# A change to a kernel

A Trainium2 kernel in Tile for eight cores. Each change is traced through the code before it is run; then its result is given, and at the end why.

## The inputs

From the reference program:

~~~python
kernel_name = 'mk_flamingo_gated_d1_seqx_r4_1186a5'
~~~

The reference program's inputs, by name, type and shape, before any split over the cores:

~~~text
x: bfloat16 [32, 256, 256]
ctx_2048: bfloat16 [32, 77, 512]
g_xattn: bfloat16 [1]
g_ffn: bfloat16 [1]
L0_xattn_Wq: bfloat16 [256, 1024]
L0_xattn_Wkv: bfloat16 [512, 2048]
L0_xattn_null_kv: bfloat16 [2, 64]
L0_xattn_Wout: bfloat16 [1024, 256]
L0_xattn_ln_scale: bfloat16 [256]
L0_xattn_ln_bias: bfloat16 [256]
L0_ffn_Wr: bfloat16 [256, 32]
L0_ffn_br: bfloat16 [32]
L0_ffn_Wg_s: bfloat16 [256, 128]
L0_ffn_bg_s: bfloat16 [128]
L0_ffn_Wu_s: bfloat16 [256, 128]
L0_ffn_bu_s: bfloat16 [128]
L0_ffn_Wd_s: bfloat16 [128, 256]
L0_ffn_bd_s: bfloat16 [256]
L0_ffn_Wg: bfloat16 [32, 256, 128]
L0_ffn_bg: bfloat16 [32, 128]
L0_ffn_Wu: bfloat16 [32, 256, 128]
L0_ffn_bu: bfloat16 [32, 128]
L0_ffn_Wd: bfloat16 [32, 128, 256]
L0_ffn_bd: bfloat16 [32, 256]
~~~

## The kernel

This version passes the check below.

~~~python
import concourse.bass as bass
import concourse.tile as tile
from concourse import mybir
from concourse.kernels.custom_comms.mesh import tile_mesh_allgather_device
BF = mybir.dt.bfloat16
F32 = mybir.dt.float32
ALU = mybir.AluOpType
ACTF = mybir.ActivationFunctionType
AX = mybir.AxisListType
def input_shard_spec():
    ax = ("core_a", "core_b", "hbm")
    return {"x": (ax, None, None), "ctx_2048": (ax, None, None)}
def kernel(tc, ins, outs):
    nc = tc.nc
    ins = {k: v[tuple(slice(None) for _ in v.shape)] for k, v in ins.items()}
    out = outs[0][:, :, :]
    NB, J = 4, 78
    with (
        tc.sbuf_pool(name="per", bufs=1) as per,
        tc.sbuf_pool(name="rot", bufs=2) as rot,
        tc.psum_pool(name="ps", bufs=1) as ps,
        tc.tile_pool(name="dr", bufs=1, space=bass.MemoryType.DRAM) as dr,
    ):
        pel = [None]
        def MM(*a, **k):
            r = nc.tensor.matmul(*a, **k)
            pel[0] = r.ins
            return r
        def TR(**k):
            r = nc.tensor.transpose(**k)
            pel[0] = r.ins
            return r
        class Rec:
            def __init__(self, eng):
                self.eng, self.ins = eng, None
            def __getattr__(self, name):
                f = getattr(self.eng, name)
                def run(*a, **k):
                    r = f(*a, **k)
                    self.ins = r.ins
                    return r
                return run
        dve = Rec(nc.vector)
        NBUF = {"w": 3, "a": 2, "x": 1, "y0": 1, "y1": 1}
        rings = {"w": [0, ["w"]], "a": [0, ["a", "y0", "a", "y1", "x"]]}
        marks = set()
        def P(ring, shape, dt, name):
            r = rings[ring]
            tag = r[1][r[0] % len(r[1])]
            r[0] += 1
            return ps.tile(shape, dt, tag=tag, bufs=NBUF[tag], name=name)
        def W(shape, dt=F32, name="w"):
            return P("w", shape, dt, name)
        def A(shape, dt=F32, name="a"):
            return P("a", shape, dt, name)
        cx = per.tile([77, 4, 512], BF, tag="cx", name="cx")
        cv = ins["ctx_2048"].rearrange("b m c -> m b c")
        nc.sync.dma_start(out=cx[:, :, 0:256], in_=cv[:, :, 0:256])
        nc.sync.dma_start(out=cx[:, :, 256:512], in_=cv[:, :, 256:512])
        nkt = per.tile([128, 1], BF, name="nkt")
        nkd = ins["L0_xattn_null_kv"].rearrange("t (d o) -> t d o", o=1)
        nc.scalar.dma_start(out=nkt[0:64, :], in_=nkd[0])
        nc.scalar.dma_start(out=nkt[64:128, :], in_=nkd[0])
        xs = per.tile([128, 8, 256], BF, name="xs")
        xv = ins["x"].rearrange("b (s p) d -> p (b s) d", p=128)
        wkv = per.tile([128, 4, 2048], BF, tag="wkv", name="wkv")
        wkv_d = ins["L0_xattn_Wkv"].rearrange("(k p) f -> p k f", p=128)
        nc.sync.dma_start(out=wkv[:, :, 0:256], in_=wkv_d[:, :, 0:256])
        nc.sync.dma_start(out=xs[:, 0:2], in_=xv[:, 0:2])
        nc.sync.dma_start(out=wkv[:, :, 256:512], in_=wkv_d[:, :, 256:512])
        nc.sync.dma_start(out=wkv[:, :, 512:1024], in_=wkv_d[:, :, 512:1024])
        nc.sync.dma_start(out=xs[:, 2:8], in_=xv[:, 2:8])
        wq = per.tile([128, 2, 1024], BF, name="wq")
        nc.sync.dma_start(out=wq[:], in_=ins["L0_xattn_Wq"].rearrange("(k p) f -> p k f", p=128))
        V = per.tile([J, NB, 16, 65], BF, name="V")
        nc.gpsimd.memset(V[:, :, :, 64:65], 1.0)
        nvd = ins["L0_xattn_null_kv"][1:2, :].unsqueeze(1).to_broadcast([1, 64, 64])
        nc.sync.dma_start(out=wkv[:, :, 1024:1536], in_=wkv_d[:, :, 1024:1536])
        nc.sync.dma_start(out=wkv[:, :, 1536:2048], in_=wkv_d[:, :, 1536:2048])
        nc.sync.dma_start(out=V[77:78, :, :, 0:64].rearrange("p b h d -> p (b h) d"), in_=nvd)
        wo = per.tile([128, 8, 256], BF, name="wo")
        nc.sync.dma_start(out=wo[:], in_=ins["L0_xattn_Wout"].rearrange("(k p) f -> p k f", p=128))
        gg = per.tile([128, 2], BF, name="gg")
        nc.sync.dma_start(out=gg[:, 0:1], in_=ins["g_xattn"].unsqueeze(0).to_broadcast([128, 1]))
        nc.sync.dma_start(out=gg[:, 1:2], in_=ins["g_ffn"].unsqueeze(0).to_broadcast([128, 1]))
        lsb = per.tile([128, 2, 256], BF, name="lsb")
        nc.sync.dma_start(out=lsb[:, 0, :], in_=ins["L0_xattn_ln_scale"].unsqueeze(0).to_broadcast([128, 256]))
        nc.sync.dma_start(out=lsb[:, 1, :], in_=ins["L0_xattn_ln_bias"].unsqueeze(0).to_broadcast([128, 256]))
        brb = per.tile([128, 32], BF, name="brb")
        nc.sync.dma_start(out=brb[:], in_=ins["L0_ffn_br"].unsqueeze(0).to_broadcast([128, 32]))
        wr = per.tile([128, 2, 32], BF, name="wr")
        nc.sync.dma_start(out=wr[:], in_=ins["L0_ffn_Wr"].rearrange("(p k) e -> p k e", k=2))
        bias_n = per.tile([66, 128], BF, name="bias_n")
        nc.sync.dma_start(out=bias_n[0:32, :], in_=ins["L0_ffn_bg"])
        nc.sync.dma_start(out=bias_n[32:33, :], in_=ins["L0_ffn_bg_s"].unsqueeze(0))
        nc.sync.dma_start(out=bias_n[33:65, :], in_=ins["L0_ffn_bu"])
        nc.sync.dma_start(out=bias_n[65:66, :], in_=ins["L0_ffn_bu_s"].unsqueeze(0))
        wg = per.tile([128, 33, 2, 128], BF, name="wg")
        wu = per.tile([128, 33, 2, 128], BF, name="wu")
        wd = per.tile([128, 33, 256], BF, name="wd")
        nc.sync.dma_start(out=wg[:, 32], in_=ins["L0_ffn_Wg_s"].rearrange("(p k) i -> p k i", k=2))
        nc.sync.dma_start(out=wu[:, 32], in_=ins["L0_ffn_Wu_s"].rearrange("(p k) i -> p k i", k=2))
        nc.sync.dma_start(out=wd[:, 32], in_=ins["L0_ffn_Wd_s"])
        bda = per.tile([33, 256], BF, name="bda")
        nc.sync.dma_start(out=bda[0:32, :], in_=ins["L0_ffn_bd"])
        nc.sync.dma_start(out=bda[32:33, :], in_=ins["L0_ffn_bd_s"].unsqueeze(0))
        for s in range(0, 32, 8):
            nc.sync.dma_start(out=wg[:, s:s + 8], in_=ins["L0_ffn_Wg"][s:s + 8].rearrange("e (p k) i -> p e k i", k=2))
            nc.sync.dma_start(out=wu[:, s:s + 8], in_=ins["L0_ffn_Wu"][s:s + 8].rearrange("e (p k) i -> p e k i", k=2))
            nc.sync.dma_start(out=wd[:, s:s + 8], in_=ins["L0_ffn_Wd"][s:s + 8].rearrange("e i h -> i e h"))
        zero = per.tile([128, 512], BF, name="zero")
        dve.memset(zero[:], 0.0)
        warm = W([128, 512], name="warm")
        for _ in range(8):
            MM(warm[:], lhsT=zero[:, 0:128], rhs=zero[:], start=True, stop=True)
        ident = per.tile([128, 128], BF, name="ident")
        dve.memset(ident[:], 0.0)
        nc.gpsimd.affine_select(out=ident[:], in_=ident[:], compare_op=ALU.not_equal, fill=1.0,
                                base=0, pattern=[[-1, 128]], channel_multiplier=1)
        mhalf = per.tile([128, 2], F32, name="mhalf")
        dve.memset(mhalf[:], -0.5)
        wT = per.tile([33, 1024], BF, name="wT")
        wdram = dr.tile([32, 1024], BF, name="wdram")
        xnT = per.tile([128, 2, 1024], BF, name="xnT")
        x1 = per.tile([128, 8, 256], F32, name="x1")
        cT = per.tile([128, 4, NB * 77], BF, name="cT")
        kT = per.tile([128, 8, NB, J], BF, name="kT")
        sel = per.tile([128, 8, J], BF, name="sel")
        mwide = per.tile([128, 8, 128], BF, name="mwide")
        bgu = per.tile([128, 66], F32, name="bgu")
        bgh = per.tile([128, 33], F32, name="bgh")
        tg = per.tile([128, 2], F32, name="tg")
        ls2 = per.tile([128, 256], F32, name="ls2")
        lb2 = per.tile([128, 256], F32, name="lb2")
        dve.memset(sel[:], 0.0)
        dve.memset(mwide[:], 0.0)
        dve.memset(wT[32:33, :], 1.0)
        def const1():
            for base in (0, -64):
                nc.gpsimd.affine_select(out=sel[:], in_=sel[:], compare_op=ALU.not_equal, fill=-1.0,
                                        base=base, pattern=[[-1, 8], [0, J]], channel_multiplier=1)
        def const2():
            nc.scalar.activation(out=tg[:], in_=gg[:], func=ACTF.Tanh)
            dve.tensor_scalar(out=ls2[:], in0=lsb[:, 0, :], scalar1=tg[:, 0:1], scalar2=None, op0=ALU.mult)
            dve.tensor_scalar(out=lb2[:], in0=lsb[:, 1, :], scalar1=tg[:, 0:1], scalar2=None, op0=ALU.mult)
        def biasT():
            pb = A([128, 66], BF, name="pb")
            TR(out=pb[:], in_=bias_n[:], identity=ident[0:66, 0:66])
            dve.tensor_copy(out=bgu[:], in_=pb[:])
            dve.tensor_scalar(out=bgh[:], in0=pb[:, 0:33], scalar1=0.5, scalar2=None, op0=ALU.mult)
        pows = [None]
        def ln_stats(src, n, eps, tag):
            st = rot.tile([128, n, 6], F32, tag=tag + "st", name="st")
            mv = rot.tile([128, n, 2], F32, tag=tag + "mv", name="mv", bufs=4)
            rs = rot.tile([128, n], F32, tag=tag + "rs", name="rs", bufs=4)
            for i, s in enumerate(src):
                dve.bn_stats(out=st[:, i, :], in_=s)
                dve.bn_aggr(out=mv[:, i, :], in_=st[:, i, :])
            nc.gpsimd.tensor_scalar(out=rs[:], in0=mv[:, :, 1], scalar1=float(eps), scalar2=None, op0=ALU.add)
            pows[0] = nc.gpsimd.tensor_tensor(out=rs[:], in0=rs[:], in1=mhalf[:, 0:n], op=ALU.pow)
            return mv, rs
        def ln1_stats(b):
            with tc.issue_after(dve.ins):
                ln1_stats_(b)
        def ln1_stats_(b):
            mv, rs = ln_stats([xs[:, 2 * b + i, :] for i in range(2)], 2, 1e-5, "l1")
            xn = rot.tile([128, 2, 256], BF, tag="xn", name="xn", bufs=4)
            for i in range(2):
                dve.tensor_scalar(out=xn[:, i, :], in0=xs[:, 2 * b + i, :], scalar1=mv[:, i, 0:1],
                                        scalar2=rs[:, i:i + 1], op0=ALU.subtract, op1=ALU.mult)
            xns[b] = xn
        xns = {}
        def ln1(b):
            xn = xns[b]
            pt = W([128, 2, 256], BF, name="pt")
            with tc.issue_after(pel[0]):
                for i in range(2):
                    for k in range(2):
                        TR(out=pt[:, k, i * 128:(i + 1) * 128], in_=xn[:, i, k * 128:(k + 1) * 128],
                           identity=ident[:])
            dve.tensor_copy(out=xnT[:, :, b * 256:(b + 1) * 256], in_=pt[:])
        def ctxT():
            dve.tensor_copy(out=kT[:, :, :, 77], in_=nkt[:].unsqueeze(2).to_broadcast([128, 8, NB]))
            for kk in range(2):
                pc = W([128, 2, NB, 78], BF, name="pc")
                for k in range(2):
                    for b in range(NB):
                        c0 = (2 * kk + k) * 128
                        TR(out=pc[:, k, b, 0:77], in_=cx[:, b, c0:c0 + 128], identity=ident[0:77, 0:77])
                nc.scalar.copy(out=cT[:, 2 * kk:2 * kk + 2].rearrange("p k (b j) -> p (k b) j", j=77),
                               in_=pc[:, :, :, 0:77].rearrange("p k b j -> p (k b) j"))
        def kproj(m):
            pk = W([128, NB, 77], name="pk")
            for k in range(4):
                mm = MM(pk[:].rearrange("p b j -> p (b j)"), lhsT=wkv[:, k, m * 128:(m + 1) * 128],
                                 rhs=cT[:, k], start=k == 0, stop=k == 3)
            nc.scalar.copy(out=kT[:, m, :, 0:77], in_=pk[:])
            return mm
        def vproj0(hh):
            pv = W([77, 512], name="pv")
            for k in range(4):
                MM(pv[:], lhsT=cT[:, k, 0:77], rhs=wkv[:, k, 1024 + hh * 512:1024 + (hh + 1) * 512],
                                 start=k == 0, stop=k == 3)
            nc.scalar.copy(out=V[0:77, 0, hh * 8:(hh + 1) * 8, 0:64], in_=pv[:].rearrange("p (h d) -> p h d", h=8))
        def vproj(c, hh):
            r0, nr = c * 128, (128, 103)[c]
            pv = W([128, 512], name="pv")
            for k in range(4):
                MM(pv[0:nr, :], lhsT=cT[:, k, 77 + r0:77 + r0 + nr],
                                 rhs=wkv[:, k, 1024 + hh * 512:1024 + (hh + 1) * 512], start=k == 0, stop=k == 3)
            vs = rot.tile([128, 512], BF, tag="vs", name="vs")
            nc.scalar.copy(out=vs[0:nr, :], in_=pv[0:nr, :])
            for b in range(1, 4):
                lo, hi = max(r0, (b - 1) * 77), min(r0 + nr, b * 77)
                if lo < hi:
                    nc.sync.dma_start(out=V[lo - (b - 1) * 77:hi - (b - 1) * 77, b, hh * 8:(hh + 1) * 8, 0:64],
                                      in_=vs[lo - r0:hi - r0, :].rearrange("p (h d) -> p h d", h=8))
        qTs = {}
        def qproj(b, j):
            if j == 0:
                qTs[b] = rot.tile([128, 8, 256], BF, tag="qT", name="qT", bufs=3)
            pq = A([128, 2, 256], name="pq")
            for i in range(2):
                m = 2 * j + i
                for k in range(2):
                    MM(pq[:, i, :], lhsT=wq[:, k, m * 128:(m + 1) * 128],
                                     rhs=xnT[:, k, b * 256:(b + 1) * 256], start=k == 0, stop=k == 1)
            nc.scalar.mul(out=qTs[b][:, 2 * j:2 * j + 2, :], in_=pq[:], mul=0.125)
        def attn(b):
            for j in range(4):
                qproj(b, j)
                yield
            qT = qTs[b]
            mT = rot.tile([128, 256], BF, tag="mT", name="mT")
            for tt in range(2):
                t = 2 * b + tt
                for q in range(2):
                    ss = [A([128, 4, J], name="s%d" % o) for o in range(2)]
                    for i in range(4):
                        p = 4 * q + i
                        for o in range(2):
                            MM(ss[o][:, i, :], lhsT=qT[64 * o:64 * o + 64, p, tt * 128:(tt + 1) * 128],
                                             rhs=kT[64 * o:64 * o + 64, p, b, :], start=True, stop=True)
                    for o in range(2):
                        dve.reduce_max(out=mwide[:, t, 64 * o + 4 * q:64 * o + 4 * q + 4], in_=ss[o][:], axis=AX.X)
                    yield
            pm = A([128, 256], BF, name="pm")
            with tc.issue_after(pel[0]):
                for tt in range(2):
                    TR(out=pm[:, tt * 128:(tt + 1) * 128], in_=mwide[:, 2 * b + tt, :], identity=ident[:])
            dve.tensor_copy(out=mT[:], in_=pm[:])
            yield
            eT = rot.tile([J, 8, 2, 256], BF, tag="eT", name="eT")
            for q in range(4):
                ss = [A([J, 512], name="sT%d" % o) for o in range(2)]
                for i in range(2):
                    p = 2 * q + i
                    for o in range(2):
                        MM(ss[o][:, i * 256:(i + 1) * 256], lhsT=kT[64 * o:64 * o + 64, p, b, :],
                                         rhs=qT[64 * o:64 * o + 64, p, :], start=True, stop=False)
                    for o in range(2):
                        MM(ss[o][:, i * 256:(i + 1) * 256], lhsT=sel[64 * o:64 * o + 64, p, :],
                                         rhs=mT[64 * o:64 * o + 64, :], start=False, stop=True)
                for o in range(2):
                    act_chain(nc.scalar.activation, out=eT[:, 2 * q:2 * q + 2, o, :],
                              in_=ss[o][:].rearrange("p (i t) -> p i t", i=2), func=ACTF.Exp)
            marks.add(b)
            yield
            obs = []
            with tc.issue_after(pows[0].ins):
                for t in (2 * b, 2 * b + 1):
                    nc.gpsimd.tensor_tensor(out=x1[:, t, :], in0=xs[:, t, :], in1=lb2[:], op=ALU.add)
            for tt in range(2):
                ob = rot.tile([128, 16, 64], BF, tag="ob", name="ob")
                obs.append(ob)
                for h0, g in ((0, 6), (6, 6), (12, 4)):
                    po = A([128, g, 65], name="po")
                    for i in range(g):
                        h = h0 + i
                        MM(po[:, i, :], lhsT=eT[:, h // 2, h % 2, tt * 128:(tt + 1) * 128],
                                         rhs=V[:, b, h, :], start=True, stop=True)
                    rr = rot.tile([128, g], F32, tag="rr%d" % g, name="rr")
                    dve.reciprocal(out=rr[:], in_=po[:, :, 64])
                    dve.tensor_tensor(out=ob[:, h0:h0 + g, :], in0=po[:, :, 0:64],
                                            in1=rr[:].unsqueeze(2).to_broadcast([128, g, 64]), op=ALU.mult)
                    yield
            oTs = []
            for tt in range(2):
                pt = A([128, 8, 128], BF, name="pt2")
                obf = obs[tt][:].rearrange("p h d -> p (h d)")
                for k in range(8):
                    TR(out=pt[:, k, :], in_=obf[:, k * 128:(k + 1) * 128], identity=ident[:])
                oT = rot.tile([128, 8, 128], BF, tag="oT", name="oT")
                nc.scalar.copy(out=oT[:], in_=pt[:])
                oTs.append(oT)
                yield
            x2 = rot.tile([128, 2, 256], BF, tag="x2", name="x2")
            for tt in range(2):
                t = 2 * b + tt
                px = A([128, 256], name="px")
                for k in range(8):
                    MM(px[:], lhsT=oTs[tt][:, k, :], rhs=wo[:, k, :], start=k == 0, stop=k == 7)
                mv, rs = ln_stats([px[:]], 1, 1e-6, "lo")
                tmp = rot.tile([128, 256], F32, tag="tmp", name="tmp")
                dve.scalar_tensor_tensor(out=tmp[:], in0=px[:], scalar=mv[:, 0, 0:1], in1=ls2[:],
                                               op0=ALU.subtract, op1=ALU.mult)
                dve.scalar_tensor_tensor(out=x1[:, t, :], in0=tmp[:], scalar=rs[:, 0:1], in1=x1[:, t, :],
                                               op0=ALU.mult, op1=ALU.add)
                yield
            mv, rs = ln_stats([x1[:, 2 * b + i, :] for i in range(2)], 2, 1e-5, "l2")
            for tt in range(2):
                t = 2 * b + tt
                dve.tensor_scalar(out=x2[:, tt, :], in0=x1[:, t, :], scalar1=mv[:, tt, 0:1], scalar2=rs[:, tt:tt + 1],
                                        op0=ALU.subtract, op1=ALU.mult)
            yield
            p2 = A([128, 2, 256], BF, name="p2")
            with tc.issue_after(pel[0]):
                for tt in range(2):
                    for k in range(2):
                        TR(out=p2[:, k, tt * 128:(tt + 1) * 128], in_=x2[:, tt, k::2], identity=ident[:])
            dve.tensor_copy(out=x2T[:, :, b * 256:(b + 1) * 256], in_=p2[:])
            yield
            pl = A([128, 2, 32], name="pl")
            with tc.issue_after(pel[0]):
                for tt in range(2):
                    t = 2 * b + tt
                    for k in range(2):
                        MM(pl[:, tt, :], lhsT=x2T[:, k, t * 128:(t + 1) * 128], rhs=wr[:, k, :],
                                         start=k == 0, stop=k == 1)
            lg = rot.tile([128, 2, 32], F32, tag="lg", name="lg")
            dve.tensor_tensor(out=lg[:], in0=pl[:], in1=brb[:].unsqueeze(1).to_broadcast([128, 2, 32]), op=ALU.add)
            af = rot.tile([128, 2, 32], F32, tag="af", name="af")
            nc.scalar.activation(out=lg[:], in_=lg[:], func=ACTF.Tanh, scale=0.5)
            dve.tensor_scalar(out=af[:], in0=lg[:], scalar1=0.5, scalar2=0.5, op0=ALU.mult, op1=ALU.add)
            m8 = rot.tile([128, 2, 8], F32, tag="m8", name="m8")
            rp = rot.tile([128, 2, 32], F32, tag="rp", name="rp")
            sm = rot.tile([128, 2], F32, tag="sm", name="sm")
            for tt in range(2):
                dve.max(out=m8[:, tt, :], in_=af[:, tt, :])
                dve.match_replace(out=rp[:, tt, :], in_to_replace=m8[:, tt, :], in_values=af[:, tt, :], imm_value=0.0)
            dve.reduce_sum(out=sm[:], in_=m8[:], axis=AX.X)
            dve.tensor_scalar(out=sm[:], in0=sm[:], scalar1=1e-9, scalar2=None, op0=ALU.add)
            dve.reciprocal(out=sm[:], in_=sm[:])
            dve.tensor_tensor(out=af[:], in0=af[:], in1=rp[:], op=ALU.subtract)
            wb = rot.tile([128, 2, 32], BF, tag="wb", name="wb")
            dve.tensor_tensor(out=wb[:], in0=af[:], in1=sm[:].unsqueeze(2).to_broadcast([128, 2, 32]), op=ALU.mult)
            yield
            pw = A([32, 256], BF, name="pw")
            with tc.issue_after(pel[0]):
                for tt in range(2):
                    TR(out=pw[:, tt * 128:(tt + 1) * 128], in_=wb[:, tt, :], identity=ident[:])
            dve.tensor_copy(out=wT[0:32, b * 256:(b + 1) * 256], in_=pw[:])
            nc.sync.dma_start(out=wdram[:, b * 256:(b + 1) * 256], in_=wT[0:32, b * 256:(b + 1) * 256])
            yield
        last_act = [None]
        tanh_form = [False]
        ffn_on = [False]
        NHEAD = 8
        def act_chain(f, **kw):
            if last_act[0] is None:
                r = f(**kw)
            else:
                with tc.issue_after(last_act[0]):
                    r = f(**kw)
            last_act[0] = r.ins
        def ffn_pair(bs):
            head = [32] + list(range(NHEAD))
            items = [(e, bs[:1]) for e in head] + [(e, bs) for e in range(NHEAD, 32)] + [(e, bs[1:]) for e in head]
            ys = {}
            pend = []
            def down(e, bl, h):
                for c, b in enumerate(bl):
                    first = b not in ys
                    if first:
                        ys[b] = ps.tile([128, 2, 256], F32, tag="y%d" % (b % 2), bufs=1, name="y")
                    for t in range(2):
                        MM(ys[b][:, t, :], lhsT=h[:, (2 * c + t) * 128:(2 * c + t + 1) * 128], rhs=wd[:, e, :],
                           start=first and t == 0, stop=False, skip_group_check=True)
            def finish(b):
                y = ys[b]
                of = rot.tile([128, 2, 256], BF, tag="of", name="of")
                for t in range(2):
                    MM(y[:, t, :], lhsT=wT[:, (2 * b + t) * 128:(2 * b + t + 1) * 128], rhs=bda[:],
                       start=False, stop=t == 1, skip_group_check=True)
                for t in range(2):
                    dve.scalar_tensor_tensor(out=of[:, t, :], in0=y[:, t, :], scalar=tg[:, 1:2],
                                             in1=x1[:, 2 * b + t, :], op0=ALU.mult, op1=ALU.add)
                ev = rot.tile([128, 8, 512], BF, tag="eT", name="ev")
                tile_mesh_allgather_device(tc, ev[:], of[:].rearrange("p t d -> p (t d)"),
                                           "R P F -> S P R F", replica_groups=[list(range(8))])
                ov = out.rearrange("(r c) (s p) d -> r p c s d", r=8, p=128)
                for r in range(8):
                    nc.sync.dma_start(out=ov[r, :, b], in_=ev[:, r].rearrange("p (t d) -> p t d", t=2))
            for n, (e, bl) in enumerate(items):
                T, t0 = 256 * len(bl), 256 * bl[0]
                if e < 32 and e % 4 == 0:
                    wbc = rot.tile([128, 4, 512], BF, tag="wbc", name="wbc", bufs=4)
                    nc.sync.dma_start(out=wbc[:, :, 0:T],
                                      in_=wdram[e:e + 4, t0:t0 + T].unsqueeze(0).to_broadcast([128, 4, T]))
                if len(bl) == 1:
                    gu = W([128, 2, 256], name="gu")
                    g, u = gu[:, 0, :], gu[:, 1, :]
                else:
                    g, u = W([128, 512], name="g")[:], W([128, 512], name="u")[:]
                for w_, p_ in ((wg, g), (wu, u)):
                    for k in range(2):
                        MM(p_, lhsT=w_[:, e, k, :], rhs=x2T[:, k, t0:t0 + T], start=k == 0, stop=k == 1)
                gb = rot.tile([128, 512], BF, tag="gb", name="gb", bufs=3)
                h1 = rot.tile([128, 512], BF, tag="h1", name="h1", bufs=4)
                tform = tanh_form[0]
                if tform:
                    th = rot.tile([128, 512], F32, tag="th", name="th", bufs=2)
                    act_chain(nc.scalar.activation, out=gb[:, 0:T], in_=g, func=ACTF.Identity, bias=bgh[:, e:e + 1], scale=0.5)
                    act_chain(nc.scalar.activation, out=th[:, 0:T], in_=g, func=ACTF.Tanh, bias=bgh[:, e:e + 1], scale=0.5)
                else:
                    act_chain(nc.scalar.activation, out=gb[:, 0:T], in_=g, func=ACTF.Silu, bias=bgu[:, e:e + 1])
                dve.scalar_tensor_tensor(out=h1[:, 0:T], in0=u, scalar=bgu[:, 33 + e:34 + e], in1=gb[:, 0:T],
                                         op0=ALU.add, op1=ALU.mult)
                h = h1
                if tform:
                    h = rot.tile([128, 512], BF, tag="h2", name="h2", bufs=2)
                    dve.scalar_tensor_tensor(out=h[:, 0:T], in0=th[:, 0:T], scalar=1.0, in1=h1[:, 0:T],
                                             op0=ALU.add, op1=ALU.mult)
                if e < 32:
                    hw = rot.tile([128, 512], BF, tag="h", name="h", bufs=5)
                    eng = nc.gpsimd if n % 2 == 0 or tform else dve
                    eng.tensor_tensor(out=hw[:, 0:T], in0=h[:, 0:T], in1=wbc[:, e % 4, 0:T], op=ALU.mult)
                    h = hw
                pend.append((e, bl, h))
                if len(pend) > 3:
                    down(*pend.pop(0))
                if n == len(items) - len(head) + 3:
                    finish(bs[0])
                yield
            for q in pend:
                down(*q)
            finish(bs[1])
            yield
        def ffn_last(b):
            t0 = b * 256
            hs = rot.tile([128, 512], BF, tag="hs", name="hs", bufs=1)
            hk = [per.tile([128, 16, 512], BF, tag="wkv", name="hk")]
            hk += [rot.tile([128, 8, 512], BF, tag="eT", name="hk") for _ in range(2)]
            ys = {}
            order = [32] + list(range(32))
            def hsel(e):
                if e == 32:
                    return hs[:]
                return hk[0][:, e, :] if e < 16 else hk[e // 8 - 1][:, e % 8, :]
            def down(e, t):
                MM(ys[t], lhsT=hsel(e)[:, t * 128:(t + 1) * 128], rhs=wd[:, e, :],
                   start=e == 32, stop=False)
            def bias(t):
                MM(ys[t], lhsT=wT[:, t0 + t * 128:t0 + (t + 1) * 128], rhs=bda[:], start=False, stop=True)
            def finish(t):
                of = rot.tile([128, 256], BF, tag="ofl", name="ofl")
                dve.scalar_tensor_tensor(out=of[:], in0=ys[t], scalar=tg[:, 1:2], in1=x1[:, 2 * b + t, :],
                                         op0=ALU.mult, op1=ALU.add)
                if t < 3:
                    ev = rot.tile([128, 8, 256], BF, tag="qT", name="evl", bufs=3)
                else:
                    ev = per.tile([128, 8, 256], BF, tag="cx", name="evl")
                tile_mesh_allgather_device(tc, ev[:], of[:], "R P F -> S P R F", replica_groups=[list(range(8))])
                ov = out.rearrange("(r c) (s p) d -> c s p r d", r=8, p=128)
                for r in range(0, 8, 2):
                    nc.sync.dma_start(out=ov[b + t // 2, t % 2, :, r:r + 2], in_=ev[:, r:r + 2])
            yl = ps.tile([128, 256], F32, tag="y0", bufs=1, name="yl")
            ys[0] = yl[:]
            pend = []
            for n, e in enumerate(order):
                if e < 32 and e % 4 == 0:
                    wbc = rot.tile([128, 4, 512], BF, tag="wbc", name="wbc", bufs=4)
                    nc.sync.dma_start(out=wbc[:], in_=wdram[e:e + 4, t0:t0 + 512].unsqueeze(0).to_broadcast([128, 4, 512]))
                g, u = W([128, 512], name="g"), W([128, 512], name="u")
                for p_, w_ in ((g, wg), (u, wu)):
                    for k in range(2):
                        MM(p_[:], lhsT=w_[:, e, k, :], rhs=x2T[:, k, t0:t0 + 512], start=k == 0, stop=k == 1)
                gb = rot.tile([128, 512], BF, tag="gb", name="gb", bufs=3)
                act_chain(nc.scalar.activation, out=gb[:], in_=g[:], func=ACTF.Silu, bias=bgu[:, e:e + 1])
                h1 = hs if e == 32 else rot.tile([128, 512], BF, tag="h1", name="h1", bufs=4)
                dve.scalar_tensor_tensor(out=h1[:], in0=u[:], scalar=bgu[:, 33 + e:34 + e], in1=gb[:],
                                         op0=ALU.add, op1=ALU.mult)
                if e < 32:
                    eng = nc.gpsimd if e % 2 == 1 and e < 30 else dve
                    eng.tensor_tensor(out=hsel(e), in0=h1[:], in1=wbc[:, e % 4, :], op=ALU.mult)
                pend.append(e)
                if len(pend) > 3:
                    e = pend.pop(0)
                    down(e, 0)
                yield
            for e in pend:
                down(e, 0)
            bias(0)
            finish(0)
            for t, tag in ((1, "y1"), (2, "x"), (3, "y0")):
                yl = ps.tile([128, 256], F32, tag=tag, bufs=1, name="yl")
                ys[t] = yl[:]
                for e in order:
                    down(e, t)
                bias(t)
                finish(t)
            yield
        def seq(*gens):
            for g in gens:
                yield from g
        def call(f, *a):
            f(*a)
            yield
        def merge(a, b, na, nb_):
            live = [a, b]
            while live:
                for g, n in ((a, na), (b, nb_)):
                    if g in live:
                        for _ in range(n):
                            if next(g, "end") == "end":
                                live.remove(g)
                                break
        def hp(g, off):
            while True:
                with tc.high_priority(off):
                    if next(g, "end") == "end":
                        return
                yield
        def zipped(a, b, na, nb_):
            while True:
                for _ in range(na):
                    if next(a, "end") == "end":
                        return
                take(b, nb_)
        def take(g, n):
            for _ in range(n):
                if next(g, "end") == "end":
                    return
        ctxT()
        kproj(0)
        kproj(1)
        ln1_stats(0)
        const1()
        for m in range(2, 8):
            kproj(m)
            if m == 5:
                ln1(0)
        for b in range(1, 4):
            ln1_stats(b)
        x2T = per.tile([128, 2, 1024], BF, tag="cx", name="x2T")
        a0, a1, a2, a3 = attn(0), attn(1), attn(2), attn(3)
        take(a0, 4)
        h0, h1 = hp(a0, 150), a1
        fill = [call(vproj0, 0), call(vproj0, 1), call(const2), call(ln1, 1), call(vproj, 0, 0), call(vproj, 0, 1)]
        for f in fill:
            take(h0, 1)
            take(f, 1)
        for _ in range(5):
            take(h0, 1)
            take(h1, 1)
        take(call(biasT), 1)
        for _ in range(4):
            take(h0, 1)
            take(h1, 1)
        take(call(vproj, 1, 0), 1)
        take(h0, 1)
        take(h1, 1)
        take(call(vproj, 1, 1), 1)
        while 1 not in marks:
            take(h1, 1)
        take(h0, 1)
        take(h1, 1)
        take(call(ln1, 2), 1)
        take(h0, 1)
        take(h1, 1)
        take(call(ln1, 3), 1)
        take(h0, 9)
        rings["a"] = [0, ["a", "y1", "a", "x"]]
        r1 = hp(h1, 150)
        f = ffn_pair([0, 1])
        n = 0
        while next(r1, "end") != "end":
            take(r1, 0)
            if n < NHEAD + 1:
                take(f, 1)
            else:
                take(a2, 1)
            n += 1
        rings["a"] = [0, ["a", "a", "x"]]
        ffn_on[0] = True
        merge(f, hp(seq(a2, a3), 150), 2, 3)
        rings["w"] = [0, ["w", "a", "w", "x", "a", "w"]]
        take(ffn_last(2), 99)
~~~

## The check

Each version is built for the chip and then run in the instruction-level simulator with its race detector on. The run must end, and the outputs must be finite and agree with the reference within bounds. A version can fail by a data race, a semaphore race, a deadlock, NaN or inf, wrong values, a read of memory that it has not written, or a refusal by the build. The simulator fills memory that was never written with NaN and refuses most reads of bytes that still belong to an earlier tile. Tile gives a tile its slot at its first write; tiles of one tag take their slots in the order in which the code first writes them, while other ready work may be reordered; a deadlock over slots is found when the kernel is built. The race detector takes semaphore waits and drains, with what follows from them, as order. Queue order serves between TensorE's matmuls and transposes, except in the row-tile case below; on another engine it does not order a compute instruction's write after an earlier compute instruction's read, whatever the distance. It also counts as data races, when nothing orders them, two engines on one PSUM bank and 32-partition quadrant, reads included; two matmuls from different row tiles of one tiling mode into one bank and quadrant; and two Pool instructions in which different Q7 cores both read or both write the same 16 partitions, the cores being counted from each operand's start partition. A wait on an engine's compute instruction covers its earlier compute instructions. Most reads of SBUF or PSUM bytes last written under another tensor's name are refused, padding included.

## Change 1, to the kernel above

~~~diff
--- before.py
+++ after.py
@@ -178,7 +178,10 @@
                     for k in range(2):
                         TR(out=pt[:, k, i * 128:(i + 1) * 128], in_=xn[:, i, k * 128:(k + 1) * 128],
                            identity=ident[:])
-            dve.tensor_copy(out=xnT[:, :, b * 256:(b + 1) * 256], in_=pt[:])
+            if b == 0:
+                dve.tensor_copy(out=xnT[:, :, 0:256], in_=pt[:])
+            else:
+                nc.scalar.copy(out=xnT[:, :, b * 256:(b + 1) * 256], in_=pt[:])
         def ctxT():
             dve.tensor_copy(out=kT[:, :, :, 77], in_=nkt[:].unsqueeze(2).to_broadcast([128, 8, NB]))
             for kk in range(2):
@@ -363,6 +366,11 @@
                 with tc.issue_after(last_act[0]):
                     r = f(**kw)
             last_act[0] = r.ins
+        wpre = {}
+        def load_wbc_last(g4):
+            wbc = rot.tile([128, 4, 512], BF, tag="wbc", name="wbc", bufs=4)
+            nc.sync.dma_start(out=wbc[:], in_=wdram[4 * g4:4 * g4 + 4, 512:1024].unsqueeze(0).to_broadcast([128, 4, 512]))
+            wpre[g4] = wbc
         def ffn_pair(bs):
             head = [32] + list(range(NHEAD))
             items = [(e, bs[:1]) for e in head] + [(e, bs) for e in range(NHEAD, 32)] + [(e, bs[1:]) for e in head]
@@ -431,6 +439,9 @@
                     down(*pend.pop(0))
                 if n == len(items) - len(head) + 3:
                     finish(bs[0])
+                if n == len(items) - 5:
+                    for g4 in range(2):
+                        load_wbc_last(g4)
                 yield
             for q in pend:
                 down(*q)
@@ -469,8 +480,9 @@
             pend = []
             for n, e in enumerate(order):
                 if e < 32 and e % 4 == 0:
-                    wbc = rot.tile([128, 4, 512], BF, tag="wbc", name="wbc", bufs=4)
-                    nc.sync.dma_start(out=wbc[:], in_=wdram[e:e + 4, t0:t0 + 512].unsqueeze(0).to_broadcast([128, 4, 512]))
+                    if e // 4 not in wpre:
+                        load_wbc_last(e // 4)
+                    wbc = wpre[e // 4]
                 g, u = W([128, 512], name="g"), W([128, 512], name="u")
                 for p_, w_ in ((g, wg), (u, wu)):
                     for k in range(2):
~~~

### Trace

1. The hunks, in order.
 - `ln1(b)`: for b ≥ 1 the evacuation of `pt` (PSUM, "w" ring, BF) into `xnT[:, :, b*256:(b+1)*256]` moves from `dve` to `nc.scalar.copy`.
 - New `wpre` and `load_wbc_last(g4)`: allocates tag "wbc" (4 slots) and loads `wdram[4*g4:4*g4+4, 512:1024]` on the sync queue.
 - `ffn_pair`: at `n == len(items) - 5` it calls the loader for g4 = 0 and 1.
 - `ffn_last`: uses `wpre[e // 4]`, loading only the groups that are absent.

2. The ScalarE copy. `pt` is `W([128, 2, 256], BF)`, 1024 bytes per partition, inside one bank. The Trainium skill's PSUM page allows ScalarE reads of any dtype at an element-aligned address, and the destination is SBUF bf16. Is there a queue cycle on ScalarE? The copy waits only for four TR results, which depend on `xn` from DVE and GpSimd and on earlier TensorE work. Neighbours on ScalarE include `kproj`/`vproj` copies, `const2`'s Tanh, q multiplications and the Exp chain. `ln1(1)` is traced before `qproj(1, ...)`, its reader, and `ln1(2)`, `ln1(3)` before a2 and a3 start. Nothing the copy waits on is traced after it, and Tile supplies the semaphore between TensorE and ScalarE on the bank. This closes at `nc.scalar.copy(out=xnT[:, :, b * 256:(b + 1) * 256], in_=pt[:])`.

3. Shapes of the prefetch. `wbc` is [128, 4, 512]; columns 512:1024 equal `t0:t0 + 512` for `ffn_last(2)` with t0 = 512. Groups 0 and 1 cover experts 0–7, groups 2–7 are loaded later. Indexing `wbc[:, e % 4, :]` is unchanged. Legal.

4. Slots of "wbc". In `items`, head is 9 long, then 24, then 9: 42 in all. Expert 8 is n = 9, so expert 20 is n = 21, 24 is n = 25, 28 is n = 29; the tail has e = 32 at n = 33, e = 0 at n = 34, e = 4 at n = 38. The trigger is n = 37. First writes therefore come as n=21, 25, 29, 34, P0, P1, n=38, then group 2. P0 takes the slot of n=21 (last used at n=24), P1 that of n=25 (last used at n=28), n=38 that of n=29 (last used at n=32). Group 2 in `ffn_last` takes the slot of n=34, last used at n = 37. Group 3 takes P0's, whose readers are e = 0..3 of `ffn_last`, traced earlier. No slot waits for a later reader; no deadlock there.

5. Who writes `wdram[0:8, 512:1024]`? Only `nc.sync.dma_start(out=wdram[:, b * 256:(b + 1) * 256], in_=wT[0:32, ...])`, the last piece of `attn(b)`: b = 2 writes 512:768, b = 3 writes 768:1024. Are both traced before n = 37 of `ffn_pair`? Tile derives dependencies from the traced order, so a read traced before the write would get a write-after-read edge, not the reverse. The yields must be counted.

6. Yields of `attn`: 4 (qproj), 4 (max), 1 (pm, step 9), 1 (scores, step 10), 6 (AV, 11–16), 2 (oT, 17–18), 2 (px, 19–20), 1 (x2, 21), 1 (p2, 22), 1 (router, 23), 1 (pw and the `wdram` DMA, 24). Total 24; the DMA is traced on the 24th `next`.

7. The driver for a0 and a1. `take(a0, 4)`: a0 at 4. Six `fill` entries: a0 at 10. Five pairs: a0 15, a1 5. Four pairs: a0 19, a1 9. After `vproj(1,0)`: a0 20, a1 10, and `marks.add(1)` happens in step 10, so the `while 1 not in marks` loop does nothing. Two more pairs: a0 22, a1 12. `take(h0, 9)` finishes a0. a1 has 12 yields left.

8. The r1 loop. Each `next(r1)` advances a1 once: 12 passes, n = 0..11. For n < 9 (`NHEAD + 1`) f advances: 9 steps, items 0–8. For n = 9, 10, 11 a2 advances: 3 steps. Then r1 ends.

9. The merge: `merge(f, hp(seq(a2, a3), 150), 2, 3)`, with f first in each round. Round k traces items 7+2k and 8+2k: round 1 gives 9, 10; round 8 gives 23, 24; round 15 gives 37, 38. Before round 15 the attention side has made 14 × 3 = 42 advances. a2 had 24 − 3 = 21 left, so it is complete, and a3 stands at 42 − 21 = 21. Its step 24, the `wdram[:, 768:1024]` write, is reached by the 45th advance, which is the third advance of round 15, after f's two.

10. So at n = 37 `load_wbc_last(0)` and `load_wbc_last(1)` are traced with columns 512:768 written and columns 768:1024 not yet written by any traced instruction. An off-by-one was checked: `n` in `ffn_pair` is the item index, the load sits before that item's `yield`, and f goes first within the round. The miss is exactly three a3 steps (22, 23, 24).

11. Could the scheduler rescue it through `tc.high_priority(150)`? The later DMA writes bytes that the traced prefetch reads, so it carries a write-after-read dependency and is placed after the prefetch whatever its priority. `wdram` has one buffer, and nothing else has written those columns. The prefetch therefore reads never-written DRAM on every schedule: rows 0–7, columns 768–1023.

12. Does this order form a cycle? The a3 write waits for P0 and P1, which wait for the products of n ≤ 28. Those use `wdram` columns 0:512, and `x2T` columns of b = 0, 1, both complete. No cycle shows, so the bad read is reached.

13. Consequence if the read were let through: `wbc[:, :, 256:512]` of P0 and P1 carries the NaN fill into `hsel(e)` for e = 0..7 of batch 3. Since `wpre` holds both groups, `if e // 4 not in wpre` skips any fresh load. The first event is still the DMA read of unwritten bytes.

14. Weighing. The ScalarE copy and the slot order close. The prefetch is traced three steps before a3 writes half its source, certainly and on every schedule. The expected first failure is the read of never-written `wdram` bytes, with NaN as its downstream face.

Verdict before the run: it reads memory that it has not written, or goes out of bounds (chance of passing: 3 in 100).

### Result

The version produced NaN or inf.

~~~text
concourse.bass_interp.WorkerFailure: Worker process crashed during simulation: 1 (exit code 1), 2 (exit code 1), 3 (exit code 1), 4 (exit code 1), 5 (exit code 1), 6 (exit code 1), 7 (exit code 1), 8 (exit code 1)
Worker 1 raised bass_rust.NonfiniteError: wdram_182 has 131072 nan elements, 50%
(The other workers' errors are in this exception's `raised`, and on stderr.)
~~~

## Trying a fix

Step 10 found it. Each prefetch broadcasts `wdram` [4, 512] to 128 partitions, 262144 elements; columns 768:1024 are unwritten at n = 37, giving the message's 131072 nan elements, 50%. The repair must trace both prefetches after a3's 24th advance, in round 15; n = 39 opens round 16.

~~~diff
--- before.py
+++ after.py
@@ -440,5 +440,5 @@
                 if n == len(items) - len(head) + 3:
                     finish(bs[0])
-                if n == len(items) - 5:
+                if n == len(items) - 3:
                     for g4 in range(2):
                         load_wbc_last(g4)
~~~

By round 16 the attention side has made 45 advances, so both halves of the source are written and the prefetch gets a read-after-write dependency. The slots change: n = 38 reuses that of n = 21, the prefetches those of n = 25 and 29, groups 2 and 3 those of n = 34 and 38. All their readers are traced earlier. The margin is one item, and the ScalarE copy remains a small unproven risk. Chance of passing: 91 in 100.

The patched version passed the check.

The pass confirms that item 39 is traced after both halves of the source are written; the patched version was not run on a chip. The patch cures the fault and keeps the prefetch, giving up two items of its lead. Nothing ties the literal `len(items) - 3` to the write: a change to `merge(f, hp(seq(a2, a3), 150), 2, 3)` or to the yields of `attn` could bring the fault back. The ScalarE copy was not tested alone.

## Why change 1 failed

The rule comes from the code and Tile's tracking by access history: a read traced before a write gets no edge from it, only a write-after-read edge on the later write. In the kernel before the change, the loads stood in `ffn_last`, traced after `merge` ended.

On a chip (not run) the prefetch would also precede the write, take whatever DRAM held as gate weights for experts 0 to 7 of b = 3, and feed them to the output through `hsel(e)`: harm, not only an objection of the checker.

The trace in hindsight. The forecast of a failure and its cause were right; the class was not: the verdict named a read of unwritten memory, and the run was recorded as NaN or inf. Steps 6 to 10 decided it, and they hold. Step 13 also gives the half of the tile that goes bad. Steps 13 and 14 put NaN downstream of a refused read, but the simulator fills unwritten memory with NaN and reported those elements in `wdram` itself. The read was reached, as step 12 concluded: the build, which finds a deadlock over slots, had finished. Step 2's ScalarE copy is kept by the patched version, which passed, so that doubt closes for this check. Step 11 rests on Tile's dependency rule, not on a guess.

To carry over. When a prefetch moves into one of several interleaved generators, count the yields to find whether the producer's write has been traced before the read; Tile cannot order a read after a write it meets later.
